# A change to a kernel

A Trainium2 kernel in raw Bass. Each change is traced through the code before it is run; then its result is given, and at the end why.

## The inputs

From the reference program:

~~~python
kernel_name = 'mk_gps_d1_gnn_r32_7e6e5c'
~~~

The reference program's inputs, by name, type and shape:

~~~text
x: float32 [3125, 256]
src: int32 [50000]
dst: int32 [50000]
edge_weight: float32 [50000]
L0_gnn_weight: float32 [256, 256]
L0_mix_wq: float32 [256, 256]
L0_mix_bq: float32 [256]
L0_mix_wk: float32 [256, 256]
L0_mix_bk: float32 [256]
L0_mix_wv: float32 [256, 256]
L0_mix_bv: float32 [256]
L0_mix_wo: float32 [256, 256]
L0_mix_bo: float32 [256]
L0_ffn_gamma: float32 [256]
L0_ffn_beta: float32 [256]
L0_ffn_Wr: float32 [256, 8]
L0_ffn_br: float32 [8]
L0_ffn_W1: float32 [8, 256, 512]
L0_ffn_b1: float32 [8, 512]
L0_ffn_W2: float32 [8, 512, 256]
L0_ffn_b2: float32 [8, 256]
~~~

## The kernel

This version passes the check below. Parts that the changes do not touch are left out, as marked.

~~~python
from contextlib import ExitStack
import concourse.bass as bass
from concourse import mybir
F32, F32R, I32, U32 = mybir.dt.float32, mybir.dt.float32r, mybir.dt.int32, mybir.dt.uint32
ALU = mybir.AluOpType
ACT = mybir.ActivationFunctionType
AX = mybir.AxisListType
P = 128
N, D = 3125, 256
T = 125
NT = N // T
E = 50000
J = -(-E // P)
LAST = E - (P - 1) * J
C = 17
CAP = C * P
NB = NT * C
CH = J // C
HEADS, HD = 8, 32
NE, HID = 8, 512
HC = HID // P
KD = D // P
W2T = 2 * T
PAIRS = NT // 2
SUM_EXPERTS = 4
EPS = 1e-5
RSQRT_BITS = 0x5F3759DF
assert CH * C == J and CH % 2 == 1 and NT % 2 == 1 and NT * T == N
def apart(eng, passed):
    eng.sem_inc(passed, 1)
def has(t):
    return not isinstance(t, int) or 0 <= t < NT
def over_tiles(eng, first, lo, hi, last, step):
    for t in range(first, lo):
        step(t, t % 2)
    with eng.Fori(lo // 2, hi // 2) as i:
        step(2 * i, 0)
        step(2 * i + 1, 1)
    for t in range(hi, last):
        step(t, t % 2)
class Steps:
    def __init__(self, eng, sem, before=0):
        self.eng, self.sem, self.before, self.n = eng, sem, before, 0
    def __call__(self, ins, passed=None):
        self.n += 1
        ins.then_inc(self.sem, 1)
        self.eng.wait_ge(self.sem, self.before + self.n)
        if passed is not None:
            apart(self.eng, passed)
def rsqrt(eng, s, v, y, a):
    s(eng.tensor_scalar(y.bitcast(I32), v.bitcast(I32), 1, None, ALU.logical_shift_right))
    s(eng.tensor_scalar(y.bitcast(I32), y.bitcast(I32), -1.0, float(RSQRT_BITS), ALU.mult, ALU.add))
    for _ in range(3):
        s(eng.scalar_tensor_tensor(a, y, -0.5, y, ALU.mult, ALU.mult))
        s(eng.tensor_tensor(a, a, v, ALU.mult))
        s(eng.scalar_tensor_tensor(y, a, 1.5, y, ALU.add, ALU.mult))
RSQRT_STEPS = 11
def build(nc, x, src, dst, edge_weight, w_gnn, wq, bq, wk, bk, wv, bv, wo, bo, gamma, beta, Wr, br,
          W1, b1, W2, b2, out):
    ctx = ExitStack()
    with ctx:
        def sb(name, shape, dt=F32, where=ctx):
            return where.enter_context(nc.sbuf_tensor(name, shape, dt))
        def sem(name):
            return ctx.enter_context(nc.semaphore(name))
        slots = nc.dram_tensor("slots", (P * NB, 4), F32, kind="Internal").ap()
        slots_by_lane = slots.rearrange("(p b) r -> p b r", p=P)
        table = nc.dram_tensor("table", (N, D), F32, kind="Internal").ap()
        mixed = nc.dram_tensor("mixed", (N, D), F32, kind="Internal").ap()
        extra = nc.dram_tensor("extra", (N, D), F32, kind="Internal").ap()
        iota_row = sb("iota_row", [P, T])
        ident = sb("ident", [P, P])
        rec = sb("rec", [P, J, 4])
        over_w = sb("over_w", [P, J])
        over_n = sb("over_n", [P, 1])
        over_any = sb("over_any", [1, 1], I32)
        ones = sb("ones", [P, 1])
        row_now = sb("row_now", [P, 1])
        col_now = sb("col_now", [P, 1], I32)
        src_f = sb("src_f", [P, J])
        with ExitStack() as early:
            src_i = sb("src_i", [P, J], I32, early)
            dst_i = sb("dst_i", [P, J], I32, early)
            weight = sb("weight", [P, J], F32, early)
            tile_i = sb("tile_i", [P, J], I32, early)
            tile_f = sb("tile_f", [P, J], F32, early)
            rest = sb("rest", [P, J], F32, early)
            zeros = sb("zeros", [P, 1700], F32, early)
            mask = sb("mask", [P, NT, J], F32, early)
# ... lines 90 to 93 left out
            before = sb("before", [P, NT], F32, early)
        w1h = sb("w1h", [P, NE, KD, HID], F32R)
        w1l = sb("w1l", [P, NE, KD, HID], F32R)
        w2h = sb("w2h", [P, NE, HC, D], F32R)
        w2l = sb("w2l", [P, NE, HC, D], F32R)
        gamma_s, beta_s = sb("gamma_s", [P, D]), sb("beta_s", [P, D])
        br_s = sb("br_s", [P, NE])
        b1_s = sb("b1_s", [P, NE, HC])
        b2_s = sb("b2_s", [NE, D])
        wr_s = sb("wr_s", [P, KD, NE])
        wr_h = sb("wr_h", [P, KD, NE], F32R)
        wr_l = sb("wr_l", [P, KD, NE], F32R)
        with ExitStack() as mid:
            q_t = sb("q_t", [P, KD, N], F32, mid)
            wq_s, wk_s, wv_s, wo_s, wg_s = (sb(n, [P, KD, D], F32, mid)
                                            for n in ("wq_s", "wk_s", "wv_s", "wo_s", "wg_s"))
            bk_s, bv_s, bo_s = (sb(n, [P, D], F32, mid) for n in ("bk_s", "bv_s", "bo_s"))
            bq_s = sb("bq_s", [P, KD], F32, mid)
            x_in = sb("x_in", [P, 2, D], F32, mid)
            xn = sb("xn", [P, 2, D], F32, mid)
            xn_t = sb("xn_t", [P, 2, KD, T], F32, mid)
            stat1 = sb("stat1", [P, 6], F32, mid)
# ... lines 116 to 127 left out
            attn = xn
            attn_t = sb("attn_t", [P, 2, KD, T], F32, mid)
            mix_out = k_map
            rec_buf = sb("rec_buf", [P, 2, C, 4], F32, mid)
            stage = sb("stage", [P, 2, NE // 4 * D * 2], F32, mid)
        with ExitStack() as between:
            over_acc = sb("over_acc", [P, NT, D], F32, between)
            over_rows = sb("over_rows", [P, D], F32, between)
            hot_now = sb("hot_now", [P, T], F32, between)
        rows = sb("rows", [P, C, D])
        onehot = sb("onehot", [P, C, T])
        slot_rec = sb("slot_rec", [P, 2, C, 4])
        mixed_in = sb("mixed_in", [P, 2, D])
        extra_in = sb("extra_in", [P, 2, D])
        x2 = sb("x2", [P, 2, D])
        z = sb("z", [P, 2, D])
        stat = sb("stat", [P, 2, 6])
        mv = sb("mv", [P, 2, 2])
        rs = sb("rs", [P, 3, 2])
        xf_h = sb("xf_h", [P, KD, W2T], F32R)
        xf_l = sb("xf_l", [P, KD, W2T], F32R)
        h = sb("h", [P, HC, W2T])
        h_h = sb("h_h", [P, 2, HC, W2T], F32R)
        h_l = sb("h_l", [P, 2, HC, W2T], F32R)
# ... lines 152 to 159 left out
        hp = ctx.enter_context(nc.psum_tensor("hp", [P, 2, HC, 256], F32))
        yp = ctx.enter_context(nc.psum_tensor("yp", [P, 2, 2, D], F32))
        agg = ctx.enter_context(nc.psum_tensor("agg", [P, 2, D], F32))
        misc = ctx.enter_context(nc.psum_tensor("misc", [P, 512], F32))
# ... lines 164 to 172 left out
        NK = P + HEADS // KD
# ... lines 174 to 193 left out
        slots_in = [sem(f"slots_in{i}") for i in range(2)]
        rest_in = [sem(f"rest_in{i}") for i in range(2)]
        row_in = [sem(f"row_in{c}") for c in range(C)]
        onehot_set, block_added, x2_set, normed, turned, xf_high, xf_low = map(sem, (
            "onehot_set", "block_added", "x2_set", "normed", "turned", "xf_high",
            "xf_low"))
        (logits_mm, diff_set, tanh_set, gate_set, gate_turned, gate_copied, bias_mm, y_begun,
         hidden_mm, h_set, h_high, h_split, expert_mm, y_added, y_stored) = map(sem, (
             "logits_mm", "diff_set", "tanh_set", "gate_set", "gate_turned", "gate_copied",
             "bias_mm", "y_begun", "hidden_mm", "h_set", "h_high", "h_split", "expert_mm",
             "y_added", "y_stored"))
        stage2_done = sem("stage2_done")
        over_counted, over_mm, over_set = sem("over_counted"), sem("over_mm"), sem("over_set")
        (over_col, over_row, over_hot, over_sum, over_added, over_row_set, over_stored, over_step) = map(sem, (
            "over_col", "over_row", "over_hot", "over_sum", "over_added", "over_row_set", "over_stored",
            "over_step"))
        norm_set, x_biased = sem("norm_set"), sem("x_biased")
        pool_passed, dve_passed, pe_passed = sem("pool_passed"), sem("dve_passed"), sem("pe_passed")
        q_pos_set, k_pos_set = sem("q_pos_set"), sem("k_pos_set")
        wr_split = sem("wr_split")
        block = ctx.enter_context(nc.Block())
        SMALL = 16 * 15
        def when_over(eng):
            eng.wait_ge(over_set, 1)
            return eng.If(eng.value_load(over_any[0:1, 0:1], min_val=0, max_val=1) > 0)
        def over_pool(pool):
            with when_over(pool):
                with pool.Fori(0, J) as j:
                    pool.wait_ge(over_col, j + 1)
                    apart(pool, pool_passed)
                    pool.indirect_dma_start(over_rows[:, :], None, table,
                                            bass.IndirectOffsetOnAxis(ap=col_now[:, 0:1], axis=0)).then_inc(over_row, 16)
        def over_pe(pe):
            with when_over(pe):
                with pe.Fori(0, J) as j:
                    pe.wait_ge(over_row, 16 * (j + 1))
                    apart(pe, pe_passed)
                    with pe.Fori(0, NT) as t:
                        pe.wait_ge(over_hot, j * NT + t + 1)
                        pe.matmul(agg[0:T, 0, :], hot_now[:, :], over_rows[:, :], start=True, stop=True).then_inc(over_sum, 1)
        def over_sp(sp):
            with when_over(sp):
                sp.wait_ge(over_added, NT * J + 1)
                sp.dma_start(extra.rearrange("(t p) n -> p t n", p=T), over_acc[0:T, :, :]).then_inc(over_stored, 16)
                sp.wait_ge(over_stored, 16)
        def over_dve(dve):
            with when_over(dve):
                dve.memset(over_acc[:, :, :], 0.0).then_inc(over_added, 1)
                dve.wait_ge(over_added, 1)
                with dve.Fori(0, J) as j:
                    dve.tensor_copy(col_now[:, :], rec[:, bass.ds(j, 1), 2].bitcast(I32)).then_inc(over_col, 1)
                    dve.tensor_copy(row_now[:, :], src_f[:, bass.ds(j, 1)]).then_inc(over_row_set, 1)
                    dve.wait_ge(over_row_set, j + 1)
                    apart(dve, dve_passed)
                    with dve.Fori(0, NT) as t:
                        q = j * NT + t
                        dve.tensor_scalar(hot_now[:, :], iota_row[:, :], row_now[:, 0:1], over_w[:, bass.ds(j, 1)],
                                          ALU.is_equal, ALU.mult).then_inc(over_hot, 1)
                        dve.wait_ge(over_hot, q + 1)
                        dve.tensor_scalar(row_now[:, :], row_now[:, :], -float(T), None, ALU.add).then_inc(over_step, 1)
                        dve.wait_ge(over_step, q + 1)
                        dve.wait_ge(over_sum, q + 1)
                        dve.tensor_tensor(over_acc[0:T, bass.ds(t, 1), :], over_acc[0:T, bass.ds(t, 1), :],
                                          agg[0:T, 0:1, :], ALU.add).then_inc(over_added, 1)
                        dve.wait_ge(over_added, q + 2)
                        apart(dve, dve_passed)
                dve.wait_ge(over_stored, 16)
        def by_chunk(w):
            return w.rearrange("(k p) n -> p k n", p=P)
        def to_rows(b):
            return b.rearrange("(a n) -> a n", a=1).to_broadcast([P, b.shape[0]])
        @block.sync
        def _(sp):
            sp.wait_ge(pads_set, 3)
            for t, v in ((src_i, src), (dst_i, dst), (weight, edge_weight)):
                sp.dma_start(t[0:P - 1, :], v[0:(P - 1) * J].rearrange("(p j) -> p j", p=P - 1)).then_inc(edges_in, 16)
                sp.dma_start(t[P - 1:P, 0:LAST], v[(P - 1) * J:E].rearrange("(p j) -> p j", p=1)).then_inc(edges_in, 16)
            sp.wait_ge(zeros_set, 1)
            sp.dma_start(slots_by_lane.rearrange("p b r -> p (b r)"), zeros[:, 0:NB * 4]).then_inc(zeros_out, 16)
            for i in range(4):
                w = N * D // T // 4
                sp.dma_start(extra.rearrange("(p a) n -> p (a n)", p=T)[:, i * w:(i + 1) * w],
                             zeros[0:T, 0:w]).then_inc(zeros_out, 16)
            def chunk(c, b, k):
                sp.dma_start(rec_buf[:, b, :, :].rearrange("p c r -> p (c r)"),
                             rec[:, bass.ds(c * C, C), :].rearrange("p c r -> p (c r)"))\
                    .then_inc(chunk_in[b], 16)
            sp.wait_ge(records_set, 1)
            chunk(0, 0, 0)
            chunk(1, 1, 0)
            with sp.Fori(1, CH // 2) as i:
                for b in range(2):
                    sp.wait_ge(chunk_out[b], 16 * C * i)
                    chunk(2 * i + b, b, i)
            sp.wait_ge(chunk_out[0], 16 * C * (CH // 2))
            chunk(CH - 1, 0, CH // 2)
            sp.wait_ge(chunk_out[0], 16 * C * (CH // 2 + 1))
            sp.wait_ge(chunk_out[1], 16 * C * (CH // 2))
            sp.wait_ge(zeros_out, 16 * 5)
            sp.wait_ge(mix_stored[0], 16 * (NT // 2))
            sp.wait_ge(mix_stored[1], 16 * (NT // 2 + 1))
            sp.wait_ge(g_stored, 16 * NT)
            sp.wait_ge(stage2_done, 1)
            over_sp(sp)
            def load(t, b, k, first=False):
                if not first:
                    sp.wait_ge(block_added, (t - 1) * C)
                sp.dma_start(slot_rec[:, b, :, :].rearrange("p c r -> p (c r)"),
                             slots_by_lane[:, bass.ds(t * C, C), :].rearrange("p c r -> p (c r)"))\
                    .then_inc(slots_in[b], 16)
                if not first:
                    sp.wait_ge(x2_set, t - 1)
                sp.dma_start(mixed_in[0:T, b, :], mixed[bass.ds(t * T, T), :]).then_inc(rest_in[b], 16)
                sp.dma_start(extra_in[0:T, b, :], extra[bass.ds(t * T, T), :]).then_inc(rest_in[b], 16)
            def store(p, b):
                sp.dma_start(out[bass.ds((2 * p + b) * T, T), :], y[0:T, b, :]).then_inc(y_stored, 16)
            for t in range(4):
                load(t, t % 2, t // 2, t < 2)
            with sp.Fori(0, PAIRS - 2) as p:
                for b in range(2):
                    load(2 * p + 4 + b, b, p + 2)
                sp.wait_ge(y_added, NE * (p + 1))
                for b in range(2):
                    store(p, b)
            load(NT - 1, 0, PAIRS)
            for p in range(PAIRS - 2, PAIRS):
                sp.wait_ge(y_added, NE * (p + 1))
                for b in range(2):
                    store(p, b)
            sp.wait_ge(y_added, NE * (PAIRS + 1))
            store(PAIRS, 0)
            sp.wait_ge(y_stored, 16 * NT)
        @block.gpsimd
        def _(pool):
            pool.iota(iota_row[:, :], [[1, T]], base=0, channel_multiplier=0,
                      allow_small_or_imprecise_dtypes=True).then_inc(consts_set, 1)
            pool.memset(ident[:, :], 0.0).then_inc(consts_set, 1)
            pool.memset(above[:, :], 1.0).then_inc(consts_set, 1)
            pool.wait_ge(consts_set, 3)
            pool.affine_select(out=ident[:, :], in_=ident[:, :], compare_op=ALU.not_equal, fill=1.0,
                               base=0, pattern=[[-1, P]], channel_multiplier=1).then_inc(consts_set, 1)
            pool.affine_select(out=above[:, :], in_=above[:, :], compare_op=ALU.is_gt, fill=0.0,
                               base=0, pattern=[[1, P]], channel_multiplier=-1).then_inc(consts_set, 1)
            pool.wait_ge(zeros_out, 16 * 5)
            def scatter(b, k):
                pool.wait_ge(chunk_in[b], 16 * (k + 1))
                apart(pool, pool_passed)
                for c in range(C):
                    pool.indirect_dma_start(
                        slots, bass.IndirectOffsetOnAxis(ap=rec_buf[:, b, c, 3:4].bitcast(I32), axis=0),
                        rec_buf[:, b, c, :], None, bounds_check=P * NB - 1, oob_is_err=False)\
                        .then_inc(chunk_out[b], 16)
            with pool.Fori(0, CH // 2) as i:
                for b in range(2):
                    scatter(b, i)
            scatter(0, CH // 2)
            pool.wait_ge(stage2_done, 1)
            pool.wait_ge(g_stored, 16 * NT)
            over_pool(pool)
            def gather(t, b, k, first=False):
                pool.wait_ge(slots_in[b], 16 * (k + 1))
                apart(pool, pool_passed)
                for c in range(C):
                    if not first:
                        pool.wait_ge(block_added, (t - 1) * C + c + 1)
                        apart(pool, pool_passed)
                    pool.indirect_dma_start(
                        rows[:, c, :], None, table,
                        bass.IndirectOffsetOnAxis(ap=slot_rec[:, b, c, 2:3].bitcast(I32), axis=0))\
                        .then_inc(row_in[c], 16)
            gather(0, 0, 0, True)
            gather(1, 1, 0)
            with pool.Fori(1, PAIRS) as p:
                for b in range(2):
                    gather(2 * p + b, b, p)
            gather(NT - 1, 0, PAIRS)
        @block.scalar
        def _(act):
# ... lines 372 to 381 left out
            def load_x(t, b):
                act.dma_start(x_in[0:T, b, :], x[bass.ds(t * T, T), :]).then_inc(x_loaded[b], 16)
            def sweep1(t, b):
# ... lines 385 to 387 left out
                if has(t + 1):
                    act.wait_ge(xn_turned, t + 2)
                    act.activation(xn_t[:, 1 - b, :, :], xn_tp, ACT.Copy).then_inc(xn_t_set, 1)
                act.wait_ge(proj_done, t + 1)
                if not isinstance(t, int) or t:
                    act.wait_ge(g_stored, 16 * t)
                    act.wait_ge(q_set, t)
                for c in range(KD):
                    act.activation(q_exp[:, c, :], q_p[b][:, c, :], ACT.Exp, bias=bq_s[:, c:c + 1]).then_inc(q_exped, 1)
                act.activation(g_out[0:T, :], g_p[0:T, :], ACT.Copy).then_inc(g_copied, 1)
                act.wait_ge(k_zed, t + 1)
                act.activation(k_exp[0:T, :], k_z[0:T, :], ACT.Exp).then_inc(k_exped, 1)
                act.wait_ge(g_copied, t + 1)
                act.dma_start(table[bass.ds(t * T, T), :], g_out[0:T, :]).then_inc(g_stored, 16)
            load_x(0, 0)
            load_x(1, 1)
            act.wait_ge(x_normed, 1)
            load_x(2, 0)
            act.wait_ge(xn_turned, 1)
            act.activation(xn_t[:, 0, :, :], xn_tp, ACT.Copy).then_inc(xn_t_set, 1)
            over_tiles(act, 0, 2, NT - 3, NT, sweep1)
            def stage_in(w, b):
                e = bass.ds(w, 1)
                act.dma_start(stage[:, b, :].rearrange("p (k n) -> p k n", k=(KD, HC)[b]),
                              (W1, W2)[b][e, :, :].rearrange("e (k p) n -> p (e k) n", p=P)).then_inc(split_in[b], 16)
            def sweep2(t, b, split=None):
                if has(t + 2):
                    if not isinstance(t, int) or t >= 0:
                        act.wait_ge(attn_mm, t + 1)
                    act.activation(q_now[:, b, :, :], q_t[:, :, bass.ds((t + 2) * T, T)], ACT.Copy).then_inc(q_copied, 1)
                if has(t):
                    act.wait_ge(attn_turned, t + 1)
                    if not isinstance(t, int) or t >= 2:
                        act.wait_ge(mix_mm, t - 1)
                    act.activation(attn_t[:, b, :, :], xn_tp, ACT.Copy).then_inc(attn_t_set, 1)
                if split is not None:
                    act.wait_ge(split_in[b], 16 * (split + 1))
                    act.activation((w1h, w2h)[b][:, bass.ds(split, 1), :, :].rearrange("p e k n -> p (e k n)"),
                                   stage[:, b, :], ACT.Copy).then_inc(split_high, 1)
                    if not (isinstance(split, int) and split == NE - 1):
                        act.wait_ge(split_low, 2 * split + b + 1)
# ... lines 429 to 448 left out
                sweep2(2 * i + 1, 1, i - 1)
            for t in range(2 * NE, 2 * NE + 2):
                sweep2(t, t % 2, NE - 1)
            for t in range(2 * NE + 2, NT + 1):
                sweep2(t, t % 2)
            act.activation(wr_h[:, :, :], wr_s[:, :, :], ACT.Copy).then_inc(wr_split, 1)
            def halves(p):
                act.wait_ge(turned, p + 1)
                act.activation(xf_h[:, :, :].rearrange("p k n -> p (k n)"), misc[:, 0:KD * W2T], ACT.Copy).then_inc(xf_high, 1)
            def expert(p, e, n):
                x_ = p * NE + e
                for c in range(HC):
                    if c % 2 == 0:
                        act.wait_ge(hidden_mm, 2 * x_ + c // 2 + 1)
                        if e or not isinstance(p, int) or p:
                            act.wait_ge(h_split, 2 * x_ + c // 2 - 1 if e or c else 2 * x_)
                    act.activation(h[:, c, 0:n], hp[:, e % 2, c, 0:n], ACT.Gelu,
                                   bias=b1_s[:, e, c:c + 1]).then_inc(h_set, 1)
            def pair(p, tiles, nxt):
                for e in range(NE):
                    expert(p, e, W2T if tiles == 2 else T + 1)
                    if e == 0:
                        act.wait_ge(diff_set, p + 1)
                        act.activation(share[0:T, 0:tiles, 1:2], share[0:T, 0:tiles, 0:1], ACT.Tanh, scale=0.5).then_inc(tanh_set, 1)
                    if e == 1:
                        act.wait_ge(gate_turned, p + 1)
                        act.activation(gate_t[:, 0:tiles, :], misc[0:NE, 0:tiles * T].rearrange("p (b n) -> p b n", b=tiles), ACT.Copy).then_inc(gate_copied, 1)
                if nxt:
                    halves(p + 1)
            halves(0)
            with act.Fori(0, PAIRS) as p:
                pair(p, 2, 2)
            pair(PAIRS, 1, 0)
        @block.tensor
        def _(pe):
            pe.wait_ge(consts_set, 5)
            pe.wait_ge(totals_done, 1)
            pe.matmul(before_p, above[:, :], totals[:, :], start=True, stop=True).then_inc(before_mm, 1)
            pe.wait_ge(over_counted, 1)
            pe.matmul(over_p, over_n[:, :], ones[:, :], start=True, stop=True).then_inc(over_mm, 1)
            pe.wait_ge(small_in, SMALL)
            def turn_xn(t, b):
                pe.wait_ge(x_normed, t + 1)
                if not isinstance(t, int) or t:
                    pe.wait_ge(xn_t_set, t)
                for c in range(KD):
                    m = pe.transpose(xn_tp[:, c, :], xn[0:T, b, c * P:(c + 1) * P], ident[0:T, 0:T])
                m.then_inc(xn_turned, 1)
            def add_kv(t, b, start=False, stop=False):
                pe.wait_ge(k_set, t + 1)
                pe.wait_ge(v_set, t + 2)
                for c in range(KD):
                    m = pe.matmul(kv_p[c], k_map[0:T, b, c * P:(c + 1) * P], v_one[0:T, b, c, :], start=start, stop=stop,
                                  skip_group_check=True)
                m.then_inc(kv_added, 1)
# ... lines 504 to 546 left out
            pe.wait_ge(kv_ready, 1)
            sweep2(-1, 1)
            over_tiles(pe, 0, 2, NT - 1, NT + 1, sweep2)
            pe.wait_ge(stage2_done, 1)
            over_pe(pe)
            def three(o, lh, ll, rh, rl, start, stop):
                pe.matmul(o, lh, rh, start=start, stop=False)
                pe.matmul(o, lh, rl, start=False, stop=False)
                return pe.matmul(o, ll, rh, start=False, stop=stop)
            def add_block(t, b, c):
                if b == 0 and c == 0 and (not isinstance(t, int) or t):
                    pe.wait_ge(x2_set, t)
                pe.wait_ge(onehot_set, t * C + c + 1)
                pe.wait_ge(row_in[c], 16 * (t + 1))
                m = pe.matmul(agg[0:T, b, :], onehot[:, c, :], rows[:, c, :], start=c == 0, stop=c == C - 1)
                m.then_inc(block_added, 1)
            def turn(p, tiles):
                pe.wait_ge(normed, p + 1)
                if not isinstance(p, int) or p:
                    pe.wait_ge(y_begun, p)
                for b in range(tiles):
                    for k in range(KD):
                        m = pe.transpose(misc[:, (k * 2 + b) * T:(k * 2 + b + 1) * T],
                                         z[0:T, b, k * P:(k + 1) * P], ident[0:T, 0:T])
                m.then_inc(turned, 1)
            def hidden(p, e, n):
                x_ = p * NE + e
                if e >= 2:
                    pe.wait_ge(h_set, HC * (x_ - 1))
                for c in range(HC):
                    for k in range(KD):
                        m = three(hp[:, e % 2, c, 0:n], w1h[:, e, k, c * P:(c + 1) * P], w1l[:, e, k, c * P:(c + 1) * P],
                                  xf_h[:, k, 0:n], xf_l[:, k, 0:n], k == 0, k == KD - 1)
                    if c % 2:
                        m.then_inc(hidden_mm, 1)
            def output(p, e, tiles):
                x_ = p * NE + e
                pe.wait_ge(y_added, x_ - 1 if e else x_)
                for b in range(tiles):
                    for c in range(HC):
                        if b == 0 and c % 2 == 0:
                            pe.wait_ge(h_split, 2 * x_ + c // 2 + 1)
                        m = three(yp[0:T, e % 2, b, :], h_h[:, e % 2, c, b * T:(b + 1) * T], h_l[:, e % 2, c, b * T:(b + 1) * T],
                                  w2h[:, e, c, :], w2l[:, e, c, :], c == 0, c == HC - 1)
                m.then_inc(expert_mm, 1)
            def pair(p, tiles, nxt):
                n = W2T if tiles == 2 else T + 1
                todo = [(b, c) for b in range(nxt) for c in range(C)]
                part = -(-len(todo) // SUM_EXPERTS)
                pe.wait_ge(xf_high, p + 1)
                pe.wait_ge(xf_low, p + 1)
                for b in range(tiles):
                    for k in range(KD):
                        m = three(misc[0:T, b * NE:(b + 1) * NE], xf_h[:, k, b * T:(b + 1) * T], xf_l[:, k, b * T:(b + 1) * T],
                                  wr_h[:, k, :], wr_l[:, k, :], k == 0, k == KD - 1)
                m.then_inc(logits_mm, 1)
                for e in range(NE):
                    hidden(p, e, n)
                    if e == 1:
                        pe.wait_ge(gate_set, p + 1)
                        for b in range(tiles):
                            m = pe.transpose(misc[0:NE, b * T:(b + 1) * T], gate[0:T, b, :], ident[0:T, 0:T])
                        m.then_inc(gate_turned, 1)
                    for b, c in todo[e * part:(e + 1) * part]:
                        add_block(2 * p + 2 + b, b, c)
                    if e == 1:
                        pe.wait_ge(gate_copied, p + 1)
                        for b in range(tiles):
                            m = pe.matmul(misc[0:T, b * D:(b + 1) * D], gate_t[:, b, :], b2_s[:, :], start=True, stop=True)
                        m.then_inc(bias_mm, 1)
                    if e == NE - 1 and nxt:
                        turn(p + 1, nxt)
                    if e:
                        output(p, e - 1, tiles)
                output(p, NE - 1, tiles)
            pe.wait_ge(wr_split, 2)
            pe.wait_ge(split_low, 2 * NE)
            for b in range(2):
                for c in range(C):
                    add_block(b, b, c)
            turn(0, 2)
            with pe.Fori(0, PAIRS - 1) as p:
                pair(p, 2, 2)
            pair(PAIRS - 1, 2, 1)
            pair(PAIRS, 1, 0)
        @block.vector
        def _(dve):
            s = Steps(dve, dve_step)
            dve.memset(src_i[96:P, LAST:J], N - 1).then_inc(pads_set, 1)
# ... lines 636 to 670 left out
            s(dve.tensor_scalar(rank[:, :], rank[:, :], float(CAP), float(2 * P * NB), ALU.is_ge, ALU.mult))
            dve.tensor_tensor(rec[:, :, 3].bitcast(I32), tile_f[:, :], rank[:, :], ALU.add).then_inc(records_set, 1)
            dve.memset(ones[:, :], 1.0)
            dve.tensor_reduce(over_n[:, :], rank[:, :], AX.X, ALU.max).then_inc(over_counted, 1)
            dve.wait_ge(over_mm, 1)
            dve.tensor_scalar(over_any[:, :], over_p, 1.0, None, ALU.min).then_inc(over_set, 1)
            done = s.n
            dve.wait_ge(small_in, SMALL)
            S1 = 2 + RSQRT_STEPS + 1
            def norm_x(t, b, k):
                s = Steps(dve, dve_step, done + t * S1)
                dve.wait_ge(x_loaded[b], 16 * (k + 1))
                s(dve.bn_stats(stat1[0:T, :], x_in[0:T, b, :]), dve_passed)
                s(dve.bn_aggr(mv1[0:T, :], stat1[0:T, :]))
                s(dve.tensor_scalar(rs1[0:T, 0:1], mv1[0:T, 1:2], EPS, None, ALU.add))
                rsqrt(dve, s, rs1[0:T, 0:1], rs1[0:T, 1:2], rs1[0:T, 2:3])
                assert s.n == S1
                if not isinstance(t, int) or t >= 2:
                    dve.wait_ge(xn_turned, t - 1)
                dve.tensor_scalar(xn[0:T, b, :], x_in[0:T, b, :], mv1[0:T, 0:1], rs1[0:T, 1:2], ALU.subtract, ALU.mult).then_inc(x_normed, 1)
            def sweep1(t, b, k=None):
                k = t // 2 if isinstance(t, int) else k
                if has(t + 2):
# ... lines 694 to 708 left out
                dve.wait_ge(k_exped, t + 1)
                dve.tensor_scalar(k_z[0:T, :], k_z[0:T, :], 0.0, None, ALU.max).then_inc(k_pos_set, 1)
                dve.wait_ge(k_pos_set, t + 1)
                dve.scalar_tensor_tensor(k_map[0:T, b, :], k_exp[0:T, :], 1.0, k_z[0:T, :], ALU.min, ALU.add).then_inc(k_set, 1)
# ... lines 713 to 729 left out
            S2 = 1
            def sweep2(t, b, k=None, split=None):
                k = t // 2 if isinstance(t, int) else k
                if has(t + 1):
# ... lines 734 to 750 left out
                if has(t - 1):
                    dve.wait_ge(x_loaded[b], 16 * ((NT + 1) // 2 + k if b == 0 else NT // 2 + k + 1))
                    dve.tensor_tensor(x_in[0:T, b, :], x_in[0:T, b, :], bo_s[0:T, :], ALU.add).then_inc(x_biased, 1)
                    dve.wait_ge(x_biased, t)
# ... lines 755 to 758 left out
                if split is not None:
                    wh, wl = ((w1h, w1l), (w2h, w2l))[b]
                    dve.wait_ge(split_high, 2 * split + b + 1)
                    dve.tensor_tensor(wl[:, bass.ds(split, 1), :, :].rearrange("p e k n -> p (e k n)"), stage[:, b, :],
                                      wh[:, bass.ds(split, 1), :, :].rearrange("p e k n -> p (e k n)").bitcast(F32),
                                      ALU.subtract).then_inc(split_low, 1)
            sweep2(-1, 1)
            for t in range(2):
# ... lines 767 to 774 left out
            done = done + NT * S2
            dve.wait_ge(wr_split, 1)
            dve.tensor_tensor(wr_l[:, :, :], wr_s[:, :, :], wr_h[:, :, :].bitcast(F32), ALU.subtract).then_inc(wr_split, 1)
            dve.wait_ge(mix_stored[0], 16 * (NT // 2))
            dve.wait_ge(mix_stored[1], 16 * (NT // 2 + 1))
            dve.wait_ge(chunk_out[0], 16 * C * (CH // 2 + 1))
            dve.wait_ge(chunk_out[1], 16 * C * (CH // 2))
            dve.memset(mv[:, :, :], 0.0).then_inc(stage2_done, 1)
            over_dve(dve)
            def one_hot(t, b, c, k):
                if c == 0:
                    dve.wait_ge(slots_in[b], 16 * (k + 1))
                if not isinstance(t, int) or t:
                    dve.wait_ge(block_added, (t - 1) * C + c + 1)
                dve.tensor_scalar(onehot[:, c, :], iota_row[:, :], slot_rec[:, b, c, 0:1], slot_rec[:, b, c, 1:2],
                                  ALU.is_equal, ALU.mult).then_inc(onehot_set, 1)
            def norms(p, tiles, s, part):
                def moments(now):
                    for b in range(tiles):
                        m = dve.bn_stats(stat[0:T, b, :], now[0:T, b, :])
                    s(m, dve_passed)
                    for b in range(tiles):
                        m = dve.bn_aggr(mv[0:T, b, :], stat[0:T, b, :])
                    s(m)
                    s(dve.tensor_scalar(rs[0:T, 0, :], mv[0:T, :, 1], EPS, None, ALU.add))
                    rsqrt(dve, s, rs[0:T, 0, :], rs[0:T, 1, :], rs[0:T, 2, :])
                if part == 0:
                    dve.wait_ge(block_added, (2 * p + tiles) * C)
                    for b in range(tiles):
                        dve.wait_ge(rest_in[b], 32 * (p + 1))
                        m = dve.tensor_tensor(z[0:T, b, :], agg[0:T, b, :], extra_in[0:T, b, :], ALU.add)
                    s(m)
                    for b in range(tiles):
                        dve.scalar_tensor_tensor(x2[0:T, b, :], z[0:T, b, :], 0.0, mixed_in[0:T, b, :], ALU.max, ALU.add).then_inc(x2_set, 1)
                    dve.wait_ge(x2_set, 2 * p + tiles)
                    moments(x2)
                if part == 1:
                    for b in range(tiles):
                        m = dve.tensor_scalar(z[0:T, b, :], x2[0:T, b, :], mv[0:T, b, 0:1], rs[0:T, 1, b:b + 1],
                                              ALU.subtract, ALU.mult)
                    s(m)
                    moments(z)
                if part == 2:
                    for b in range(tiles):
                        m = dve.scalar_tensor_tensor(z[0:T, b, :], z[0:T, b, :], mv[0:T, b, 0:1], gamma_s[0:T, :], ALU.subtract, ALU.mult)
                    s(m)
                    for b in range(tiles):
                        m = dve.scalar_tensor_tensor(z[0:T, b, :], z[0:T, b, :], rs[0:T, 1, b:b + 1], beta_s[0:T, :], ALU.mult, ALU.add)
                    m.then_inc(normed, 1)
            def norm_steps(tiles):
                return 1 + 2 * (3 + RSQRT_STEPS) + 2
            def low_halves(p):
                dve.wait_ge(xf_high, p + 1)
                dve.tensor_tensor(xf_l[:, :, :].rearrange("p k n -> p (k n)"), misc[:, 0:KD * W2T],
                                  xf_h[:, :, :].rearrange("p k n -> p (k n)").bitcast(F32), ALU.subtract).then_inc(xf_low, 1)
            ROUTE = 10
            def route(p, tiles, s, part):
                if part == 0:
                    dve.wait_ge(logits_mm, p + 1)
                    s(dve.tensor_tensor(logit[0:T, 0:tiles, :], misc[0:T, 0:tiles * NE].rearrange("p (b e) -> p b e", b=tiles),
                                        br_s[0:T, :].unsqueeze(1).to_broadcast([T, tiles, NE]), ALU.add), dve_passed)
                    for b in range(tiles):
                        m = dve.max(top[0:T, b, :], logit[0:T, b, :])
                    s(m)
                    dve.tensor_tensor(share[0:T, 0:tiles, 0:1], top[0:T, 0:tiles, 0:1], top[0:T, 0:tiles, 1:2],
                                      ALU.subtract).then_inc(diff_set, 1)
                    for b in range(tiles):
                        m = dve.max_index(top_at[0:T, b, :], top[0:T, b, :], logit[0:T, b, :])
                    s(m)
                    s(dve.tensor_copy(top_f[0:T, 0:tiles, 0:2], top_at[0:T, 0:tiles, 0:2]))
                else:
                    dve.wait_ge(tanh_set, p + 1)
                    dve.tensor_scalar(share[0:T, 0:tiles, 2:3], share[0:T, 0:tiles, 1:2], 0.5, 0.5, ALU.mult, ALU.add)
                    s(dve.tensor_scalar(share[0:T, 0:tiles, 3:4], share[0:T, 0:tiles, 1:2], -0.5, 0.5, ALU.mult, ALU.add))
                    for b in range(tiles):
                        m = dve.tensor_scalar(gate[0:T, b, :], iota_row[0:T, 0:NE], top_f[0:T, b, 0:1], share[0:T, b, 2:3],
                                              ALU.is_equal, ALU.mult)
                    s(m)
                    for b in range(tiles):
                        m = dve.tensor_scalar(logit[0:T, b, :], iota_row[0:T, 0:NE], top_f[0:T, b, 1:2], share[0:T, b, 3:4],
                                              ALU.is_equal, ALU.mult)
                    s(m)
                    dve.tensor_tensor(gate[0:T, 0:tiles, :], gate[0:T, 0:tiles, :], logit[0:T, 0:tiles, :], ALU.add).then_inc(gate_set, 1)
                    dve.wait_ge(gate_set, p + 1)
            ROUTE_STEPS = 7
            def split(p, e, n):
                x_ = p * NE + e
                if e >= 2:
                    dve.wait_ge(expert_mm, x_ - 1)
                for g in range(2):
                    r = slice(2 * g, 2 * g + 2)
                    dve.wait_ge(h_set, HC * x_ + 2 * g + 2)
                    dve.tensor_copy(h_h[:, e % 2, r, 0:n], h[:, r, 0:n]).then_inc(h_high, 1)
                    dve.wait_ge(h_high, 2 * x_ + g + 1)
                    dve.tensor_tensor(h_l[:, e % 2, r, 0:n], h[:, r, 0:n], h_h[:, e % 2, r, 0:n].bitcast(F32), ALU.subtract).then_inc(h_split, 1)
            def begin_y(p, tiles):
                dve.wait_ge(bias_mm, p + 1)
                if not isinstance(p, int) or p:
                    dve.wait_ge(y_stored, 16 * 2 * p)
                dve.tensor_tensor(y[0:T, 0:tiles, :], misc[0:T, 0:tiles * D].rearrange("p (b n) -> p b n", b=tiles),
                                  x2[0:T, 0:tiles, :], ALU.add).then_inc(y_begun, 1)
                dve.wait_ge(y_begun, p + 1)
            def add_y(p, e, tiles):
                x_ = p * NE + e
                dve.wait_ge(expert_mm, x_ + 1)
                for b in range(tiles):
                    m = dve.scalar_tensor_tensor(y[0:T, b, :], yp[0:T, e % 2, b, :], gate[0:T, b, e:e + 1], y[0:T, b, :],
                                                 ALU.mult, ALU.add)
                m.then_inc(y_added, 1)
                dve.wait_ge(y_added, x_ + 1)
            def pair(p, tiles, nxt, s):
                n = W2T if tiles == 2 else T + 1
                todo = [(b, c) for b in range(nxt) for c in range(C)]
                part = -(-len(todo) // SUM_EXPERTS)
                for e in range(NE):
                    for b, c in todo[e * part:(e + 1) * part]:
                        one_hot(2 * p + 2 + b, b, c, p + 1)
                    if e == 0:
                        route(p, tiles, s, 0)
                    split(p, e, n)
                    if e == 0:
                        route(p, tiles, s, 1)
                    if e == 1:
                        begin_y(p, tiles)
                    if e:
                        add_y(p, e - 1, tiles)
                    if nxt and e >= SUM_EXPERTS and e < SUM_EXPERTS + 3:
                        norms(p + 1, nxt, s, e - SUM_EXPERTS)
                if nxt:
                    low_halves(p + 1)
                add_y(p, NE - 1, tiles)
            s = Steps(dve, dve_step, done)
            for b in range(2):
                for c in range(C):
                    one_hot(b, b, c, 0)
            for part in range(3):
                norms(0, 2, s, part)
            low_halves(0)
            done = done + s.n
            PER = ROUTE_STEPS + norm_steps(2)
            with dve.Fori(0, PAIRS - 1) as p:
                s = Steps(dve, dve_step, done + p * PER)
                pair(p, 2, 2, s)
                assert s.n == PER, s.n
            done = done + (PAIRS - 1) * PER
            s = Steps(dve, dve_step, done)
            pair(PAIRS - 1, 2, 1, s)
            pair(PAIRS, 1, 0, s)
_INS = ["x", "src", "dst", "edge_weight", "L0_gnn_weight", "L0_mix_wq", "L0_mix_bq", "L0_mix_wk", "L0_mix_bk",
        "L0_mix_wv", "L0_mix_bv", "L0_mix_wo", "L0_mix_bo", "L0_ffn_gamma", "L0_ffn_beta", "L0_ffn_Wr",
        "L0_ffn_br", "L0_ffn_W1", "L0_ffn_b1", "L0_ffn_W2", "L0_ffn_b2"]
def kernel(**inputs):
# ... lines 927 to 932 left out
    for name in _INS:
        a = _np.ascontiguousarray(inputs[name])
        arrays[f"in_{name}"] = a
        args.append(nc.dram_tensor(f"in_{name}", a.shape, _mybir.dt.from_np(a.dtype), kind="ExternalInput").ap())
    args.append(nc.dram_tensor("out_0", (N, D), F32, kind="ExternalOutput").ap())
# ... lines 938 to 941 left out
~~~

## The check

Each version is built for the chip and then run in the instruction-level simulator with its race detector on. The run must end, and the outputs must be finite and agree with the reference within bounds. A version can fail by a data race, a semaphore race, a deadlock, NaN or inf, wrong values, a read of memory that it has not written, or a refusal by the build. The simulator fills memory that was never written with NaN and refuses most reads of bytes that still belong to an earlier tile.

## Change 1, to the kernel above

~~~diff
--- before.py
+++ after.py
@@ -23,6 +23,8 @@
 W2T = 2 * T
 PAIRS = NT // 2
 SUM_EXPERTS = 4
+PART = -(-2 * C // SUM_EXPERTS)
+HIGH = PART
 EPS = 1e-5
 RSQRT_BITS = 0x5F3759DF
 assert CH * C == J and CH % 2 == 1 and NT % 2 == 1 and NT * T == N
@@ -70,14 +72,9 @@
         extra = nc.dram_tensor("extra", (N, D), F32, kind="Internal").ap()
         iota_row = sb("iota_row", [P, T])
         ident = sb("ident", [P, P])
-        rec = sb("rec", [P, J, 4])
-        over_w = sb("over_w", [P, J])
         over_n = sb("over_n", [P, 1])
         over_any = sb("over_any", [1, 1], I32)
         ones = sb("ones", [P, 1])
-        row_now = sb("row_now", [P, 1])
-        col_now = sb("col_now", [P, 1], I32)
-        src_f = sb("src_f", [P, J])
         with ExitStack() as early:
             src_i = sb("src_i", [P, J], I32, early)
             dst_i = sb("dst_i", [P, J], I32, early)
@@ -103,6 +100,12 @@
         wr_s = sb("wr_s", [P, KD, NE])
         wr_h = sb("wr_h", [P, KD, NE], F32R)
         wr_l = sb("wr_l", [P, KD, NE], F32R)
+        edges = ExitStack()
+        rec = sb("rec", [P, J, 4], F32, edges)
+        over_w = sb("over_w", [P, J], F32, edges)
+        row_now = sb("row_now", [P, 1], F32, edges)
+        col_now = sb("col_now", [P, 1], I32, edges)
+        src_f = sb("src_f", [P, J], F32, edges)
         with ExitStack() as mid:
             q_t = sb("q_t", [P, KD, N], F32, mid)
             wq_s, wk_s, wv_s, wo_s, wg_s = (sb(n, [P, KD, D], F32, mid)
@@ -134,8 +137,10 @@
             over_acc = sb("over_acc", [P, NT, D], F32, between)
             over_rows = sb("over_rows", [P, D], F32, between)
             hot_now = sb("hot_now", [P, T], F32, between)
-        rows = sb("rows", [P, C, D])
-        onehot = sb("onehot", [P, C, T])
+        edges.close()
+        rows = sb("rows", [P, C, D], F32R)
+        rows_h = sb("rows_h", [P, HIGH, D], F32R)
+        onehot = sb("onehot", [P, 2, PART, T], F32R)
         slot_rec = sb("slot_rec", [P, 2, C, 4])
         mixed_in = sb("mixed_in", [P, 2, D])
         extra_in = sb("extra_in", [P, 2, D])
@@ -211,6 +216,11 @@
         pool_passed, dve_passed, pe_passed = sem("pool_passed"), sem("dve_passed"), sem("pe_passed")
         q_pos_set, k_pos_set = sem("q_pos_set"), sem("k_pos_set")
         wr_split = sem("wr_split")
+        rows_high, rows_low = sem("rows_high"), sem("rows_low")
+        def part_of(nxt, e):
+            todo = [(b, c) for b in range(nxt) for c in range(C)]
+            part = -(-len(todo) // SUM_EXPERTS)
+            return todo[e * part:(e + 1) * part], e * part
         block = ctx.enter_context(nc.Block())
         SMALL = 16 * 15
         def when_over(eng):
@@ -358,7 +368,7 @@
                         pool.wait_ge(block_added, (t - 1) * C + c + 1)
                         apart(pool, pool_passed)
                     pool.indirect_dma_start(
-                        rows[:, c, :], None, table,
+                        rows[:, c, :].bitcast(F32), None, table,
                         bass.IndirectOffsetOnAxis(ap=slot_rec[:, b, c, 2:3].bitcast(I32), axis=0))\
                         .then_inc(row_in[c], 16)
             gather(0, 0, 0, True)
@@ -455,6 +465,15 @@
             def halves(p):
                 act.wait_ge(turned, p + 1)
                 act.activation(xf_h[:, :, :].rearrange("p k n -> p (k n)"), misc[:, 0:KD * W2T], ACT.Copy).then_inc(xf_high, 1)
+            def high_rows(p, nxt, e):
+                blocks, first = part_of(nxt, e)
+                for i, (b, c) in enumerate(blocks):
+                    t, q = 2 * p + b, first + i
+                    if q >= HIGH or not isinstance(p, int) or p:
+                        act.wait_ge(block_added, 2 * p * C + max(q - HIGH + 1, 0))
+                    act.wait_ge(row_in[c], 16 * (t + 1))
+                    act.activation(rows_h[:, q % HIGH, :], rows[:, c, :].bitcast(F32), ACT.Copy,
+                                   scale=slot_rec[:, b, c, 1:2]).then_inc(rows_high, 1)
             def expert(p, e, n):
                 x_ = p * NE + e
                 for c in range(HC):
@@ -464,8 +483,14 @@
                             act.wait_ge(h_split, 2 * x_ + c // 2 - 1 if e or c else 2 * x_)
                     act.activation(h[:, c, 0:n], hp[:, e % 2, c, 0:n], ACT.Gelu,
                                    bias=b1_s[:, e, c:c + 1]).then_inc(h_set, 1)
+                    if c % 2:
+                        if c == 1 and (e >= 2 or not isinstance(p, int) or p):
+                            act.wait_ge(expert_mm, x_ - 1 if e >= 2 else p * NE)
+                        act.wait_ge(h_set, HC * x_ + c + 1)
+                        act.activation(h_h[:, e % 2, c - 1:c + 1, 0:n], h[:, c - 1:c + 1, 0:n], ACT.Copy).then_inc(h_high, 1)
             def pair(p, tiles, nxt):
                 for e in range(NE):
+                    high_rows(p + 1, nxt, e)
                     expert(p, e, W2T if tiles == 2 else T + 1)
                     if e == 0:
                         act.wait_ge(diff_set, p + 1)
@@ -475,6 +500,8 @@
                         act.activation(gate_t[:, 0:tiles, :], misc[0:NE, 0:tiles * T].rearrange("p (b n) -> p b n", b=tiles), ACT.Copy).then_inc(gate_copied, 1)
                 if nxt:
                     halves(p + 1)
+            for e in range(NE):
+                high_rows(0, 2, e)
             halves(0)
             with act.Fori(0, PAIRS) as p:
                 pair(p, 2, 2)
@@ -553,13 +580,17 @@
                 pe.matmul(o, lh, rh, start=start, stop=False)
                 pe.matmul(o, lh, rl, start=False, stop=False)
                 return pe.matmul(o, ll, rh, start=False, stop=stop)
-            def add_block(t, b, c):
-                if b == 0 and c == 0 and (not isinstance(t, int) or t):
-                    pe.wait_ge(x2_set, t)
-                pe.wait_ge(onehot_set, t * C + c + 1)
-                pe.wait_ge(row_in[c], 16 * (t + 1))
-                m = pe.matmul(agg[0:T, b, :], onehot[:, c, :], rows[:, c, :], start=c == 0, stop=c == C - 1)
-                m.then_inc(block_added, 1)
+            def add_blocks(p, nxt, e):
+                blocks, first = part_of(nxt, e)
+                for i, (b, c) in enumerate(blocks):
+                    t, q = 2 * p + b, first + i
+                    if q == 0 and (not isinstance(p, int) or p):
+                        pe.wait_ge(x2_set, 2 * p)
+                    if i == 0:
+                        pe.wait_ge(onehot_set, SUM_EXPERTS * p + e + 1)
+                    pe.wait_ge(rows_low, t * C + c + 1)
+                    pe.matmul(agg[0:T, b, :], onehot[:, e % 2, i, :], rows_h[:, q % HIGH, :], start=c == 0, stop=False)
+                    pe.matmul(agg[0:T, b, :], onehot[:, e % 2, i, :], rows[:, c, :], start=False, stop=c == C - 1).then_inc(block_added, 1)
             def turn(p, tiles):
                 pe.wait_ge(normed, p + 1)
                 if not isinstance(p, int) or p:
@@ -591,8 +622,6 @@
                 m.then_inc(expert_mm, 1)
             def pair(p, tiles, nxt):
                 n = W2T if tiles == 2 else T + 1
-                todo = [(b, c) for b in range(nxt) for c in range(C)]
-                part = -(-len(todo) // SUM_EXPERTS)
                 pe.wait_ge(xf_high, p + 1)
                 pe.wait_ge(xf_low, p + 1)
                 for b in range(tiles):
@@ -607,8 +636,7 @@
                         for b in range(tiles):
                             m = pe.transpose(misc[0:NE, b * T:(b + 1) * T], gate[0:T, b, :], ident[0:T, 0:T])
                         m.then_inc(gate_turned, 1)
-                    for b, c in todo[e * part:(e + 1) * part]:
-                        add_block(2 * p + 2 + b, b, c)
+                    add_blocks(p + 1, nxt, e)
                     if e == 1:
                         pe.wait_ge(gate_copied, p + 1)
                         for b in range(tiles):
@@ -621,9 +649,8 @@
                 output(p, NE - 1, tiles)
             pe.wait_ge(wr_split, 2)
             pe.wait_ge(split_low, 2 * NE)
-            for b in range(2):
-                for c in range(C):
-                    add_block(b, b, c)
+            for e in range(NE):
+                add_blocks(0, 2, e)
             turn(0, 2)
             with pe.Fori(0, PAIRS - 1) as p:
                 pair(p, 2, 2)
@@ -781,13 +808,24 @@
             dve.wait_ge(chunk_out[1], 16 * C * (CH // 2))
             dve.memset(mv[:, :, :], 0.0).then_inc(stage2_done, 1)
             over_dve(dve)
-            def one_hot(t, b, c, k):
-                if c == 0:
-                    dve.wait_ge(slots_in[b], 16 * (k + 1))
-                if not isinstance(t, int) or t:
-                    dve.wait_ge(block_added, (t - 1) * C + c + 1)
-                dve.tensor_scalar(onehot[:, c, :], iota_row[:, :], slot_rec[:, b, c, 0:1], slot_rec[:, b, c, 1:2],
-                                  ALU.is_equal, ALU.mult).then_inc(onehot_set, 1)
+            def low_rows(p, nxt, e):
+                blocks, first = part_of(nxt, e)
+                for b in sorted({b for b, c in blocks}):
+                    cs = [c for b_, c in blocks if b_ == b]
+                    i, n = blocks.index((b, cs[0])), len(cs)
+                    if cs[0] == 0:
+                        dve.wait_ge(slots_in[b], 16 * (p + 1))
+                    if i == 0 and (e >= 2 or not isinstance(p, int) or p):
+                        dve.wait_ge(block_added, 2 * p * C + max(e - 1, 0) * len(part_of(nxt, 0)[0]))
+                    m = dve.tensor_tensor(onehot[:, e % 2, i:i + n, :], iota_row[:, :].unsqueeze(1).to_broadcast([P, n, T]),
+                                          slot_rec[:, b, cs[0]:cs[-1] + 1, 0:1].to_broadcast([P, n, T]), ALU.is_equal)
+                if blocks:
+                    m.then_inc(onehot_set, 1)
+                for b, c in blocks:
+                    dve.wait_ge(rows_high, (2 * p + b) * C + c + 1)
+                    dve.scalar_tensor_tensor(rows[:, c, :], rows[:, c, :].bitcast(F32), slot_rec[:, b, c, 1:2],
+                                             rows_h[:, (first + blocks.index((b, c))) % HIGH, :].bitcast(F32),
+                                             ALU.mult, ALU.subtract).then_inc(rows_low, 1)
             def norms(p, tiles, s, part):
                 def moments(now):
                     for b in range(tiles):
@@ -863,8 +901,6 @@
                     dve.wait_ge(expert_mm, x_ - 1)
                 for g in range(2):
                     r = slice(2 * g, 2 * g + 2)
-                    dve.wait_ge(h_set, HC * x_ + 2 * g + 2)
-                    dve.tensor_copy(h_h[:, e % 2, r, 0:n], h[:, r, 0:n]).then_inc(h_high, 1)
                     dve.wait_ge(h_high, 2 * x_ + g + 1)
                     dve.tensor_tensor(h_l[:, e % 2, r, 0:n], h[:, r, 0:n], h_h[:, e % 2, r, 0:n].bitcast(F32), ALU.subtract).then_inc(h_split, 1)
             def begin_y(p, tiles):
@@ -884,11 +920,8 @@
                 dve.wait_ge(y_added, x_ + 1)
             def pair(p, tiles, nxt, s):
                 n = W2T if tiles == 2 else T + 1
-                todo = [(b, c) for b in range(nxt) for c in range(C)]
-                part = -(-len(todo) // SUM_EXPERTS)
                 for e in range(NE):
-                    for b, c in todo[e * part:(e + 1) * part]:
-                        one_hot(2 * p + 2 + b, b, c, p + 1)
+                    low_rows(p + 1, nxt, e)
                     if e == 0:
                         route(p, tiles, s, 0)
                     split(p, e, n)
@@ -904,9 +937,8 @@
                     low_halves(p + 1)
                 add_y(p, NE - 1, tiles)
             s = Steps(dve, dve_step, done)
-            for b in range(2):
-                for c in range(C):
-                    one_hot(b, b, c, 0)
+            for e in range(NE):
+                low_rows(0, 2, e)
             for part in range(3):
                 norms(0, 2, s, part)
             low_halves(0)
~~~

### Trace

1. The diff, in order.
- Constants: `PART = -(-2 * C // SUM_EXPERTS)` = 9 and `HIGH` = 9.
- SBUF: `rec`, `over_w`, `row_now`, `col_now`, `src_f` move to an `edges` stack after `wr_l`, closed before `rows`. `rows` becomes F32R, `rows_h` [P, 9, D] is new, and `onehot` becomes [P, 2, 9, T] F32R.
- Semaphores `rows_high` and `rows_low`; helper `part_of(nxt, e)`.
- Pool: gather destination bitcast to F32.
- ACT: `high_rows` in the prologue and in each expert; the copy into `h_h`, with `h_high`, moves here.
- PE: `add_block` becomes `add_blocks`, two matmuls per block.
- DVE: `one_hot` becomes `low_rows`; `split` loses its `h_set` wait and its copy.

2. Space after the change. `edges` frees 6256 + 1564 + 4 + 4 + 1564 = 9392 bytes per partition before the tail. `rows_h` adds 9216 and `onehot` grows from 8500 to 9000. Net growth is about 324 bytes, small; some tail tensors are in left-out lines, so the total cannot be formed.

3. Does `rows` land on `rec` while somebody still reads it? SP loads chunks from `rec`, then waits both `chunk_out` semaphores and `stage2_done`, then runs `over_sp`, and only then issues `load(0)`. Pool's gather waits `slots_in[b]`. On the overflow path SP waits `over_added` at NT * J + 1 and `over_stored`, so the DVE reads of `rec`, `over_w` and `src_f` are over. `rows_h` is first written after `row_in`, `onehot` after `over_dve` on DVE itself. The early `dve.memset(mv...)` sits about 44,400 bytes beyond the start of `edges`, past its 9392 bytes. The `slots_in` wait closes this question.

4. Operands. The one-hot is 0 or 1 and is written as F32R by DVE. `rows_h` is written as F32R by ACT as w times row. The low half is written by DVE as w * row - rows_h into an F32R view. The two matmuls have a 125-column stationary operand and 256 moving columns, the same widths as `three(yp[0:T]...)`. ACT computes `func(scale * in + bias)` and accepts a [128,1] scale pointer, as the Trainium skill's ScalarE page says. Unused slots carry weight 0 over a finite table row. The values are sound.

5. The `h_h` move. ACT increments `h_high` at c = 1 and c = 3, so expert x_ reaches 2x_ + 1 and 2x_ + 2, which `split` awaits. Before the copy ACT waits `h_set` at HC * x_ + c + 1, its own Gelu completion. Reuse of `h_h[e % 2]` needs `expert_mm` at x_ - 1; for e = 0 and 1 of a later pair it waits p * NE, which covers both. PE runs `output(p - 1, 7)` before pair p, so the wait can be met. Closed by `act.wait_ge(expert_mm, x_ - 1 if e >= 2 else p * NE)`.

6. Ring indices with nxt = 2. The 34 blocks split as q = 0..8, 9..17, 18..26, 27..33, and nothing for e >= 4. `onehot_set` gains four per pair, matching `SUM_EXPERTS * p + e + 1`. DVE reuses the one-hot half of part e - 2 after `block_added` reaches 34p + 9(e - 1). ACT reuses `rows_h[q % 9]` after 34p + q - 8, i.e. block q - 9 done.

7. First trip, p = 0, blocks of pair 1. ACT at e = 0 waits `block_added` 34, met by the prologue. At e = 1, q = 9 waits 35, and PE adds part 0 after `hidden(0, 0)`, with `rows_low` coming from DVE's part 0. q = 17 is tile 3, c = 0: `row_in[0]` at 64, whose gather needs tile 2's block 0, already in part 0. At e = 2, q = 26 is c = 9 of tile 3 and needs q = 9, added in part 1. No cycle appears in the ordinary pair.

8. `rows` chain: Pool fills, ACT reads after `row_in`, DVE overwrites in place after `rows_high`, PE reads after `rows_low`, and the next gather waits `block_added`. PE's dropped `row_in` wait is carried by that chain. `slot_rec` is reloaded after `block_added` of the tile two back, which follows its ACT and DVE reads too. Both questions close on the `block_added` waits.

9. Last trips: do all engines use the same nxt? PE and DVE run `Fori(0, PAIRS - 1)` with `pair(p, 2, 2)`, then `pair(PAIRS - 1, 2, 1)`, then `pair(PAIRS, 1, 0)`. ACT still has `with act.Fori(0, PAIRS) as p:` and `pair(p, 2, 2)`. PAIRS = 12, so ACT runs p = 11 with nxt = 2. Before this diff nxt on ACT decided only whether `halves(p + 1)` ran, so 2 and 1 were equal. Now it feeds `high_rows(p + 1, nxt, e)`.

10. ACT at p = 11. The call is `high_rows(12, 2, e)`, with tiles 24 (b = 0) and 25 (b = 1). NT is 25, so tile 25 does not exist. At e = 0, q = 0..8 are blocks of tile 24 and `row_in[c]` reaches 400; these pass. At e = 1, q = 9..16 wait `block_added` 408 + 1 to 408 + 8. PE with nxt = 1 has parts of five: blocks 0..4 at e = 0 and 5..9 at e = 1, the latter fed by `rows_high` values ACT has already given, since DVE needs at most 408 + 10. So these pass as well.

11. Then q = 17 is (b, c) = (1, 0). `block_added` 417 is reachable, as ten blocks give 418. Next comes `act.wait_ge(row_in[c], 16 * (t + 1))` with t = 25: 416 on `row_in[0]`. Pool gathers tiles 0..24 once each, ending in `gather(NT - 1, 0, PAIRS)`, so `row_in[0]` stops at 25 * 16 = 400. No other instruction increments it.

12. Consequence: ACT stops before `expert(11, 1)`. `gate_copied` for p = 11 never comes, so PE waits at `pe.wait_ge(gate_copied, p + 1)`. DVE waits in `split(11, 1)` for `h_high`, and SP waits on `y_added`.

13. Weighing: memory reuse, operand values and ordinary pairs trace cleanly. The one fault is ACT's loop, which treats the next pair as two tiles when one remains. It does not depend on the schedule: the awaited count is above the total ever given. No printed line produces an earlier race or bad value. The forecast is a deadlock in the twelfth pair.

Verdict before the run: it deadlocks (chance of passing: 3 in 100).

### Result

The version deadlocked.

~~~text
DeadlockException: Deadlock detected!
simulate(): machine quiescent with 16 timeline(s) still parked — deadlock:
  The program has branches, so an instruction said to be still to come may never run.
  Core 0: ACT is stuck at I-1502 (Activation, kernel.py:475): row_in0 (Sem148) is 400 and must be >= 416. Everything found on this core that adds to it has run; PL I-847 (DMACopy, kernel.py:370) is the last in program order.
  Core 0: SP is stuck at I-224 (DMACopy, kernel.py:319): y_added (Sem185) is 88 and must be >= 96. DVE I-5459 (TensorScalarPtr, kernel.py:917) would add 1, but comes 6 instructions after I-5450, where DVE is stuck; 15 more instructions would add to it.
  Core 0: PL is stuck at I-5709 (EventSemaphore, just after kernel.py:370): barrier_Pool_Activation_PE_DVE_SP_gather (Sem96) is 0 and must be >= 4. ACT I-5700 (Drain, just after kernel.py:490) would add 1, but comes 213 instructions after I-1502, where ACT is stuck; 3 more instructions would add to it.
  Core 0: DVE is st
~~~

## Trying a fix

Steps 9 to 12 found this fault: ACT, at `I-1502`, has `row_in0` at 400 and awaits 416, tile 25's count; SP's `y_added` at 88, not 96, is the knock-on. The DVE entry is cut. ACT's loop must end one pair sooner, with `nxt` 1 following.

~~~diff
--- before.py
+++ after.py
@@ -504,6 +504,7 @@
                 high_rows(0, 2, e)
             halves(0)
-            with act.Fori(0, PAIRS) as p:
+            with act.Fori(0, PAIRS - 1) as p:
                 pair(p, 2, 2)
+            pair(PAIRS - 1, 2, 1)
             pair(PAIRS, 1, 0)
         @block.tensor
~~~

All three engines now split tile 24 into parts of 5, 5, 5 and 2 blocks. ACT's largest ring wait is 408 + 8, reached before block 16, and its `row_in` waits stop at 400. `halves(12)` still runs once. No memory is added. The new risk is the last two pairs, where a race or a wrong value could have been hidden, but their counts for `onehot_set`, `rows_high`, `rows_low` and `expert_mm` agree. Chance of passing: 90 in 100.

The patched version passed the check.

The run confirms that ACT's peeled pair removes the deadlock and that the last two pairs pass the check; the patched version was not run on a chip. The patch cures the fault, since no wait for tile 25 is left. It gives up nothing of the change and adds no semaphore wait. The printed lines show no other place to mend, as PE and DVE already peel that pair.

## Why change 1 failed

The rule comes from the code and the message: a wait above all the increments in the program never ends, so every engine whose waits are worked out from the number of tiles in the next pair must use the number that pair really holds. A chip would hang too by the same count (not run). Before the change ACT read `nxt` only in `if nxt:`, where 2 and 1 act alike, so its longer loop did no harm.

The trace in hindsight. Steps 9 and 11 decided it and hold, and the patched version, which changes only ACT's loop bounds and tail call, passes. Step 10 is right that those waits pass, but not that ACT has already given every value when e = 1 begins: e = 0 brings `rows_high` to 408 + 9, and the value 408 + 10 for block 9 comes from q = 9 at e = 1, once `block_added` reaches 409. In the failing run the DVE line is cut off and no PE line is visible, so the exact stopping points that step 12 gives for those two engines stay likely. Step 7 names the gather's need at q = 26 (block 9 of tile 2); ACT's ring wait there asks more, 34 + 18 = 52, also reached in part 1. Step 2 left the space total open because of left-out lines; the runs show that the build fitted. The patched version's pass agrees with steps 5 to 8 but settles nothing about the chip.

To carry over. When new per-tile work is hung on an argument that one engine used only as a true-or-false flag, compare that engine's loop bounds and tail calls with the other engines', and compute the last semaphore value waited for against the producer's total.
